# Hybrid layer: attention, two-tap S4D mixing and gated FFN, run twice

A Trainium2 kernel in raw Bass, and a series of changes to it. Each change is traced through the code, then its result is given.

Five engine programs run side by side, and named semaphores are all that orders them. After attention for eight token tiles, four FFN passes (`n` from 0 to 3, `M` = 6 channel blocks each) follow: passes 0 and 1 serve the first FFN of the two batches, passes 2 and 3 the second, with the S4D step between. In each pass PE transposes normalised rows into `BANK_H` (banks 4 and 5), ACT and DVE split them into `h_head` and `h_tail`, and PE multiplies them into the gate and up banks; ACT applies Silu, DVE fuses the two, and PE accumulates the down projection in `BANK_DOWN`. A guard, `void_beyond`, adds NaN to `down_scale_all` if a rounded weight exceeds `FP8_LARGEST`: PE sums the flags into column 0 of `BANK_H[0]` and DVE reads the sum. PE runs passes 0 to 2 in a `pe.Fori` loop and pass 3 after it.

## The inputs

The reference program's inputs, by name, type and shape:

~~~text
L0_attn_a_x: float32 [2, 512, 256]
L0_attn_a_qkv: float32 [256, 768]
L0_attn_a_o_proj: float32 [256, 256]
L0_attn_a_gamma: float32 [256]
L0_attn_a_beta: float32 [256]
L0_attn_b_D_param: float32 [256]
L0_attn_b_log_dt: float32 [256]
L0_attn_b_A_real_log: float32 [256, 8]
L0_attn_b_A_imag: float32 [256, 8]
L0_attn_b_C_re: float32 [256, 8]
L0_attn_b_C_im: float32 [256, 8]
L0_ffn_gate_w: float32 [256, 768]
L0_ffn_up_w: float32 [256, 768]
L0_ffn_down_w: float32 [768, 256]
L0_ffn_gate_scale: float32 [768]
L0_ffn_up_scale: float32 [768]
L0_ffn_down_scale: float32 [256]
~~~

## The kernel

This version passes the check below. Parts that the changes do not touch are left out, as marked.

~~~python
from contextlib import ExitStack
import numpy as np
import concourse.bass as bass
from concourse import mybir
F32 = mybir.dt.float32
F16 = mybir.dt.float16
BF16 = mybir.dt.bfloat16
U32 = mybir.dt.uint32
I32 = mybir.dt.int32
ALU = mybir.AluOpType
ACT = mybir.ActivationFunctionType
AX_X = mybir.AxisListType.X
P = 128
EPS = 1e-5
MASKED = -3.0e38
WARM_UP = 14
ROUND = 1.5 * 2.0**23
FP8_LARGEST = 464.0
LOG2E = float(np.float32(np.log2(np.e)))
LN2_HI = 0.693145751953125
LN2_LO = float(np.log(2.0) - LN2_HI)
TWO_PI = [6.28125, 0.0019340515136718750, float(2 * np.pi - 6.28125 - 0.0019340515136718750)]
PI_BELOW = float(np.nextafter(np.float32(np.pi), np.float32(0)))
def hybrid_layer(nc, x, qkv, o_proj, gamma, beta, d_param, log_dt, a_real_log, a_imag, c_re, c_im,
                 gate_w, up_w, down_w, gate_scale, up_scale, down_scale, out):
    B, S, H = x.shape
    KEY = qkv.shape[1] // 3
    I = gate_w.shape[1]
    N = a_imag.shape[1]
    T = S // P
    C = H // P
    M = I // P
    K = B * T
    HN = C * N
    assert KEY == H and C == 2 and T == 4 and B == 2 and H * 2 == 512
    ctx = ExitStack()
    with ctx:
        def sb(name, shape, dt=F32):
            return ctx.enter_context(nc.sbuf_tensor(name, shape, dt))
        def sem(name):
            return ctx.enter_context(nc.semaphore(name))
        x_in = sb("x_in", [P, K, H])
        x_plus = sb("x_plus", [P, K, H])
        x1 = sb("x1", [P, K, H])
        x2 = sb("x2", [P, K, H])
        x3 = x_plus
        x4 = x_in
        normed = sb("normed", [P, K, H])
# ... lines 49 to 72 left out
        largest = sb("largest", [P, 4])
        beyond = sb("beyond", [P, 4])
        down_scale_all = sb("down_scale_all", [P, H])
        ident = sb("ident", [P, P])
# ... lines 77 to 101 left out
        FUSED = 4
# ... lines 103 to 113 left out
        psum = ctx.enter_context(nc.psum_tensor("psum", [P, 8, 512], F32))
        taps_dram = nc.dram_tensor("taps_dram", (2, H), F32)
        x_loaded = [sem(f"x_loaded{n}") for n in range(K // 2)]
        q_loaded, k_loaded, v_loaded, wo_loaded = sem("q_loaded"), sem("k_loaded"), sem("v_loaded"), sem("wo_loaded")
        params_loaded, scales_loaded = sem("params_loaded"), sem("scales_loaded")
        a_loaded, c_loaded = sem("a_loaded"), sem("c_loaded")
        w_loaded = [sem("gate_loaded"), sem("up_loaded"), sem("down_loaded")]
        down_scale_loaded = sem("down_scale_loaded")
        taps_stored, taps_loaded, out_stored = sem("taps_stored"), sem("taps_loaded"), sem("out_stored")
        pool_step = sem("pool_step")
        ident_ready, consts_ready = sem("ident_ready"), sem("consts_ready")
        params_turned, params_ready = sem("params_turned"), sem("params_ready")
        scales_turned, scales_ready = sem("scales_turned"), sem("scales_ready")
        dve_step = sem("dve_step")
        stats_ready = [sem(f"stats_ready{n}") for n in range(4)]
        rstd_ready = [sem(f"rstd_ready{n}") for n in range(4)]
        shift_ready = [None] + [sem(f"shift_ready{n}") for n in (1, 2, 3)]
        z2_ready = sem("z2_ready")
        z_ready, z_turned = sem("z_ready"), sem("z_turned")
        xn_by_act, xn_by_dve = sem("xn_by_act"), sem("xn_by_dve")
        w_turned_pe, w_turned_ready = sem("w_turned_pe"), sem("w_turned_ready")
        wqk_made, wvo_made, wqk_ready, wvo_ready = sem("wqk_made"), sem("wvo_made"), sem("wqk_ready"), sem("wvo_ready")
        g_made, g_by_act, g_by_dve = sem("g_made"), sem("g_by_act"), sem("g_by_dve")
        v_made, v_by_act, v_by_dve = sem("v_made"), sem("v_by_act"), sem("v_by_dve")
        x_plus_ready = sem("x_plus_ready")
        scores_made, max_ready, probs_ready = sem("scores_made"), sem("max_ready"), sem("probs_ready")
        probs_turned, probs_cols_ready = sem("probs_turned"), sem("probs_cols_ready")
        attn_made, x1_ready = sem("attn_made"), sem("x1_ready")
        squares_ready, norms_made, norms_read = sem("squares_ready"), sem("norms_made"), sem("norms_read")
        x_plus_scales_ready = sem("x_plus_scales_ready")
        beyond_ready, beyond_summed = sem("beyond_ready"), sem("beyond_summed")
        fit_ready, bound_squared, bound_ready = sem("fit_ready"), sem("bound_squared"), sem("bound_ready")
        grid_ready, gate_up_ready, down_ready = sem("grid_ready"), sem("gate_up_ready"), sem("down_ready")
        h_ready = [sem("h_first_ready"), sem("h_second_ready")]
        h_turned, h_head_ready, h_tail_ready = sem("h_turned"), sem("h_head_ready"), sem("h_tail_ready")
        gate_made, up_made, gated_ready = sem("gate_made"), sem("up_made"), sem("gated_ready")
        fused_ready, f_head_ready = sem("fused_ready"), sem("f_head_ready")
        f_tail_by_pool, f_tail_by_dve = sem("f_tail_by_pool"), sem("f_tail_by_dve")
        down_made, down_read = sem("down_made"), sem("down_read")
        x2_by_pool, x2_by_dve, x3_ready, lag_ready, x4_by_pool, x4_by_dve = sem("x2_by_pool"), sem("x2_by_dve"), sem("x3_ready"), sem("lag_ready"), sem("x4_by_pool"), sem("x4_by_dve")
        tanh_in, tanh_out, trig_in, trig_out, magnitude_ready, taps_ready = sem("tanh_in"), sem("tanh_out"), sem("trig_in"), sem("trig_out"), sem("magnitude_ready"), sem("taps_ready")
        POOL_TAILS = (1, 3, 4)
        DVE_TAILS = tuple(m for m in range(M) if m not in POOL_TAILS)
        BANK_WT, BANK_WQK, BANK_WVO, BANK_PARAMS, BANK_SCALES, BANK_NORMS = [4, 5, 3], 2, 3, 7, 4, 5
        BANK_Z = [[0, 1], [4, 5]]
        BANK_G = [[6, 7], [0, 1]]
        BANK_V = [[2, 3], [4, 5]]
        BANK_S, BANK_PT, BANK_O = [6, 7], [2, 3], [0, 1]
        raws = (gate_raw, up_raw, down_raw)
        def flat(tensor):
            return tensor[:].rearrange("p c n -> p (c n)")
        BANK_H, BANK_GATE, BANK_UP, BANK_DOWN = [4, 5], [6, 2], [7, 3], [0, 1]
        x_tiles = x.rearrange("b (t p) h -> p (b t) h", p=P)
        out_tiles = out.rearrange("b (t p) h -> p (b t) h", p=P)
        tile_of = [(b, t) for b in range(B) for t in range(T)]
        block = ctx.enter_context(nc.Block())
        @block.sync
        def _(sp):
            def load_x(n):
                sp.dma_start(x_in[:, 2 * n:2 * n + 2, :], x_tiles[:, 2 * n:2 * n + 2, :]).then_inc(x_loaded[n], 16)
            def load_chunks(to, array, loaded):
                sp.dma_start(to, array.rearrange("(c p) n -> p c n", p=P)).then_inc(loaded, 16)
            def load_rows(to, vectors, loaded):
                at = 0
                for vector in vectors:
                    n = vector.shape[0] // P
                    sp.dma_start(to[at:at + n, :], vector.rearrange("(m p) -> m p", p=P)).then_inc(loaded, 16)
                    at += n
# ... lines 182 to 195 left out
            sp.wait_ge(taps_ready, 1)
            with nc.allow_non_contiguous_dma(reason="256 taps, one per partition"):
                for k in range(2):
                    sp.dma_start(taps_dram.ap()[k].rearrange("(c p) -> p c", p=P), taps[:, k, :]).then_inc(taps_stored, 16)
            sp.wait_ge(taps_stored, 32)
            sp.dma_start(taps_all[:], taps_dram.ap().partition_broadcast(P)).then_inc(taps_loaded, 16)
            def store(tiles):
                sp.dma_start(out_tiles[:, tiles, :], x4[:, tiles, :]).then_inc(out_stored, 16)
# ... lines 204 to 212 left out
        def _(pool):
            count = [0]
            def step(ins):
                count[0] += 1
                ins.then_inc(pool_step, 1)
                pool.wait_ge(pool_step, count[0])
# ... lines 219 to 222 left out
            def load_s4d(n, array, loaded):
                pool.dma_start(s4d_in[:, n, :].rearrange("p (c n) -> p c n", c=C),
                               array.rearrange("(c p) n -> p c n", p=P)).then_inc(loaded, 16)
            load_s4d(0, a_real_log, a_loaded)
            load_s4d(1, a_imag, a_loaded)
            def inverse_std(n, k, count=1, twice=False, negative_mean=False):
                pool.wait_ge(stats_ready[n], k + count)
                factor, eps = (1.0 + EPS, EPS * EPS) if twice else (1.0, EPS)
# ... lines 231 to 240 left out
            def mark(ins):
                count[0] += 1
                ins.then_inc(pool_step, 1)
            def settle():
                pool.wait_ge(pool_step, count[0])
            at = lambda n: s4d[:, n, 0:HN]
            omega, cr, ci, decay = s4d_in[:, 1, :], s4d_in[:, 2, :], s4d_in[:, 3, :], at(7)
            def product(n, left, right, op=ALU.mult):
                mark(pool.tensor_tensor(at(n), left, right, op))
# ... lines 250 to 301 left out
            for k in range(0, K, 2):
                inverse_std(0, k, 2, twice=True)
                if k == T - 2:
                    load_s4d(2, c_re, c_loaded)
# ... lines 306 to 334 left out
            for part in pieces:
                mark(pool.tensor_tensor(flat(down_q)[:, part], flat(down_raw)[:, part], grid[2][:, part], ALU.subtract))
            inverse_std(1, 0, 2, negative_mean=True)
            pool.wait_ge(bound_squared, 1)
            pool.tensor_tensor(bound[:, 4, :], bound[:, 3, :], pos_half[:], ALU.pow).then_inc(bound_ready, 1)
            taps_begin()
            inverse_std(1, 2, 2, negative_mean=True)
            pool.wait_ge(fit_ready, 1)
            for m in range(M):
                pool.tensor_scalar(down16[:, m, :], down_q[:, m, :], bound[:, 6, m:m + 1], 1.0, ALU.mult,
                                   ALU.mult).then_inc(down_ready, 1)
            inverse_std(1, T, 2, negative_mean=True)
            taps_middle()
            inverse_std(1, T + 2, 2, negative_mean=True)
            taps_end()
            def tail(n, m):
                pool.wait_ge(f_head_ready, M * n + m + 1)
                pool.tensor_tensor(f_tail[:, m, :], fused[:, m % FUSED, :], f_head[:, m, :],
                                   ALU.subtract).then_inc(f_tail_by_pool, 1)
            def residual(n, new, old, tiles, ready):
                for k in tiles:
                    pool.wait_ge(down_read, K * n + k + 1)
                    pool.tensor_tensor(new[:, k, :], scaled_down[:, k, :], old[:, k, :], ALU.add).then_inc(ready, 1)
            def lag_tap():
                pool.wait_ge(taps_loaded, 16)
                for t in range(T):
                    pool.wait_ge(z2_ready, t + 1)
                    mark(pool.tensor_tensor(x_lag[:, t, :], x_lag[:, t, :], taps_all[:, 1, :], ALU.mult))
            def add_lag(t):
                pool.tensor_tensor(x2_lag[:, t, :], x2[:, T + t, :], x_lag[:, t, :], ALU.add).then_inc(lag_ready, 1)
            for n in range(2 * B):
                first = T * (n - 1)
                if n in (1, 2):
# ... lines 368 to 376 left out
                    if n == 2:
                        add_lag(2)
                        add_lag(3)
                        tail(n, POOL_TAILS[0])
                    inverse_std(3, first, 2, negative_mean=True)
                    tail(n, POOL_TAILS[1])
                    inverse_std(3, first + 2, 2)
# ... lines 384 to 394 left out
        def _(act):
            def turned(w):
                act.wait_ge(w_turned_pe, w + 1)
                act.activation(w_turned[:, w, :, :].rearrange("p c n -> p (c n)"), psum[:, BANK_WT[w], :],
                               ACT.Copy).then_inc(w_turned_ready, 1)
            def xn_chunk(b):
                act.wait_ge(params_ready, 1)
                act.wait_ge(z_turned, C * b + 1)
                act.activation(xn_cols[:, b, 0, :], psum[:, BANK_Z[b][0], :], ACT.Identity, scale=gammas[:, 0:1],
                               bias=betas[:, 0:1]).then_inc(xn_by_act, 1)
            def g_part(b):
                act.wait_ge(g_made, C * b + 1)
                act.activation(g_cols[:, b, 0, :], psum[:, BANK_G[b][0], :], ACT.Copy,
                               scale=float(KEY) ** -0.5).then_inc(g_by_act, 1)
            def v_part(b):
                act.wait_ge(v_made, 2 * b + 1)
                act.activation(v_rows[:, b, 0:2, :].rearrange("p t n -> p (t n)"), psum[:, BANK_V[b][0], :],
                               ACT.Copy).then_inc(v_by_act, 1)
            turned(0)
            turned(1)
            xn_chunk(0)
            act.wait_ge(wqk_made, 1)
            act.activation(wqk[:].rearrange("p c n -> p (c n)"), psum[:, BANK_WQK, :], ACT.Copy).then_inc(wqk_ready, 1)
            act.wait_ge(tanh_in, 1)
            act.activation(s4d[:, 3, :], s4d[:, 2, :], ACT.Tanh, scale=0.5).then_inc(tanh_out, 1)
            turned(2)
            g_part(0)
            act.wait_ge(wvo_made, 1)
            act.activation(wvo[:].rearrange("p c n -> p (c n)"), psum[:, BANK_WVO, :], ACT.Copy).then_inc(wvo_ready, 1)
            xn_chunk(1)
            act.wait_ge(trig_in, 1)
# ... lines 426 to 429 left out
            act.wait_ge(scales_turned, 1)
            act.activation(scales[:], psum[:, BANK_SCALES, 0:2 * M], ACT.Copy).then_inc(scales_ready, 1)
            def square_weights(w):
                act.wait_ge(w_loaded[w], 16)
                act.activation(square[w][:], flat(raws[w]), ACT.Square).then_inc(squares_ready, 1)
            def add_norm(k):
                act.wait_ge(x_plus_scales_ready, 1)
                act.activation(x_plus[:, k, :], x_in[:, k, :], ACT.Identity, scale=one_rstd[:, k:k + 1],
                               bias=neg_mean_rstd[:, 0, k:k + 1]).then_inc(x_plus_ready, 1)
            def normalise(n, k, source):
                b, t = tile_of[k]
                act.wait_ge(shift_ready[n], k + 1 if n == 1 else 2 * b + t + 1)
                act.activation(h_rows[:, k % T, :], source[:, k, :], ACT.Identity, scale=rstd[:, n, k:k + 1],
                               bias=neg_mean_rstd[:, n, k:k + 1]).then_inc(h_ready[t // 2], 1)
            def exp_scores(k):
                W = P * (k % T + 1)
                act.wait_ge(max_ready, k + 1)
                if k >= 2:
                    act.wait_ge(probs_turned, k - 1)
                act.activation(probs[:, k % 2, 0:W], psum[:, BANK_S[k % 2], 0:W], ACT.Exp,
                               bias=neg_max[:, k:k + 1], accum_out=row_sum[:, k:k + 1]).then_inc(probs_ready, 1)
            def copy_probs(k):
                W = P * (k % T + 1)
                act.wait_ge(probs_turned, k + 1)
                if k >= 2:
                    act.wait_ge(attn_made, k - 1)
                act.activation(probs_cols[:, k % 2, 0:W], psum[:, BANK_PT[k % 2], 0:W],
                               ACT.Copy).then_inc(probs_cols_ready, 1)
            def copy_h(n):
                for c in range(C):
                    act.wait_ge(h_turned, C * n + c + 1)
                    act.activation(h_head[:, c, :], psum[:, BANK_H[c], :], ACT.Copy).then_inc(h_head_ready, 1)
            square_weights(0)
            exp_scores(0)
# ... lines 464 to 481 left out
            def gate(n, m):
                act.wait_ge(gate_made, M * n + m + 1)
                act.activation(gated[:, m % 2, :], psum[:, BANK_GATE[m % 2], :], ACT.Silu,
                               scale=gate_scales[:, m:m + 1]).then_inc(gated_ready, 1)
            for n in range(2 * B):
# ... lines 487 to 489 left out
                for m in range(M):
# ... lines 491 to 493 left out
                    act.activation(f_head[:, m, :], fused[:, m % FUSED, :], ACT.Copy).then_inc(f_head_ready, 1)
                    if n == 0 and m in (1, 2):
                        for k in range(T + 2 * (m - 1), T + 2 * m):
                            normalise(1, k, x1)
                    if n == 1 and m == 2:
                        for t in range(T):
                            act.wait_ge(shift_ready[2], t + 1)
                            act.activation(x_lag[:, t, :], x2[:, t, :], ACT.Identity, scale=rstd[:, 2, t:t + 1],
                                           bias=neg_mean_rstd[:, 2, t:t + 1]).then_inc(z2_ready, 1)
                    if n in (1, 2) and m == 3:
                        for k in range(T * (n - 1), T * (n - 1) + 2):
                            normalise(3, k, x3)
        @block.vector
        def _(dve):
            count = [0]
            def step(ins):
                count[0] += 1
                ins.then_inc(dve_step, 1)
                dve.wait_ge(dve_step, count[0])
            def mark(ins):
                count[0] += 1
                ins.then_inc(dve_step, 1)
            def settle():
                dve.wait_ge(dve_step, count[0])
            def tile_stats(n, tiles, source):
                for k in tiles:
                    mark(dve.bn_stats(stats[:, n, k, :], source[:, k, :]))
                settle()
                for k in tiles:
                    dve.bn_aggr(mean_var[:, n, k, :], stats[:, n, k, :]).then_inc(stats_ready[n], 1)
            def normalise(tiles):
                for k in tiles:
                    dve.wait_ge(rstd_ready[0], k + 1)
                    dve.tensor_scalar(normed[:, k, :], x_in[:, k, :], mean_var[:, 0, k, 0:1], rstd[:, 0, k:k + 1],
                                      ALU.subtract, ALU.mult).then_inc(z_ready, 1)
            def first_stats(b):
                for k in range(T * b, T * b + T, 2):
                    dve.wait_ge(x_loaded[k // 2], 16)
                    tile_stats(0, [k, k + 1], x_in)
            first_stats(0)
            normalise(range(T))
            dve.wait_ge(params_turned, 1)
            dve.tensor_copy(params[:], psum[:, BANK_PARAMS, 0:4 * C]).then_inc(params_ready, 1)
            def xn_chunk(b):
                dve.wait_ge(params_ready, 1)
                dve.wait_ge(z_turned, C * b + 2)
                dve.tensor_scalar(xn_cols[:, b, 1, :], psum[:, BANK_Z[b][1], :], gammas[:, 1:2], betas[:, 1:2],
                                  ALU.mult, ALU.add).then_inc(xn_by_dve, 1)
            def g_chunk(b):
                dve.wait_ge(g_made, C * b + 2)
                dve.tensor_scalar(g_cols[:, b, 1, :], psum[:, BANK_G[b][1], :], float(KEY) ** -0.5, None,
                                  ALU.mult).then_inc(g_by_dve, 1)
            def v_half(b):
                dve.wait_ge(v_made, 2 * b + 2)
                dve.tensor_copy(v_rows[:, b, 2:4, :].rearrange("p t n -> p (t n)"),
                                psum[:, BANK_V[b][1], :]).then_inc(v_by_dve, 1)
            W2 = HN + C
            st = lambda n, w=HN: s4d[:, n, 0:w]
# ... lines 552 to 574 left out
            def reduce_angle():
                step(dve.tensor_scalar(st(14), st(13), 1.0 / (2.0 * np.pi), ROUND, ALU.mult, ALU.add))
                step(dve.tensor_scalar(st(14), st(14), -ROUND, None, ALU.add))
                for part in TWO_PI:
                    step(dve.scalar_tensor_tensor(out=st(13), in0=st(14), scalar=-part, in1=st(13), op0=ALU.mult, op1=ALU.add))
                dve.tensor_scalar(st(9), st(13), -PI_BELOW, PI_BELOW, ALU.max, ALU.min).then_inc(trig_in, 1)
            def magnitude():
                w, a = s4d_in[:, 1, :], st(7)
                mark(dve.tensor_tensor(st(27), a, a, ALU.mult))
                mark(dve.tensor_tensor(st(28), w, w, ALU.mult))
                dve.wait_ge(trig_out, 1)
                step(dve.tensor_scalar(st(15), st(10), -1.0, 1.0, ALU.mult, ALU.add))
                mark(dve.reciprocal(st(16), st(15)))
                step(dve.tensor_tensor(st(28), st(27), st(28), ALU.add))
                dve.reciprocal(st(29), st(28))
                dve.scalar_tensor_tensor(out=st(17), in0=st(10), scalar=2.0, in1=st(16), op0=ALU.mult,
                                         op1=ALU.mult).then_inc(magnitude_ready, 1)
            def weight_grid(w):
                dve.wait_ge(w_loaded[w], 16)
                step(dve.tensor_scalar(grid[w][:].bitcast(U32), flat(raws[w]).bitcast(U32), 0x7F800000, None, ALU.bitwise_and))
                dve.tensor_scalar(grid[w][:], grid[w][:], 2.0**-6, 1.5 * 2.0**20, ALU.max, ALU.mult).then_inc(grid_ready, 1)
            def largest_weight(w):
                rounded = (gate16, up16, down_q)[w]
                mark(dve.tensor_reduce(largest[:, w:w + 1], flat(rounded), AX_X, ALU.max, apply_absolute_value=True))
            def mark_beyond():
                settle()
                step(dve.tensor_reduce(largest[:, 3:4], largest[:, 0:3], AX_X, ALU.max))
                dve.tensor_scalar(beyond[:, 0:1], largest[:, 3:4], FP8_LARGEST, None, ALU.is_gt).then_inc(beyond_ready, 1)
            def void_beyond():
                dve.wait_ge(beyond_summed, 1)
                step(dve.tensor_scalar(beyond[:, 1:2], psum[:, BANK_H[0], 0:1], 0.0, 3e38, ALU.is_gt, ALU.mult))
                step(dve.tensor_scalar(beyond[:, 2:3], beyond[:, 1:2], 3e38, None, ALU.mult))
                step(dve.tensor_tensor(beyond[:, 3:4], beyond[:, 2:3], beyond[:, 2:3], ALU.subtract))
                step(dve.tensor_scalar(down_scale_all[:], down_scale_all[:], beyond[:, 3:4], None, ALU.add))
            def read_norms():
                dve.wait_ge(norms_made, 1)
                mark(dve.tensor_scalar(bound[:, 0, :], psum[:, BANK_NORMS, 0:M], 2.26, 5e-4, ALU.mult, ALU.add))
                dve.tensor_scalar(bound[:, 1, :], psum[:, BANK_NORMS, M:2 * M], 2.26, 5e-4, ALU.mult,
                                  ALU.add).then_inc(norms_read, 1)
            def bound_gate_up():
                dve.wait_ge(norms_read, 1)
                dve.wait_ge(scales_ready, 1)
                mark(dve.tensor_tensor(bound[:, 2, :], gate_scales, up_scales, ALU.mult))
                settle()
                mark(dve.tensor_tensor(bound[:, 2, :], bound[:, 2, :], bound[:, 2, :], ALU.mult))
                mark(dve.tensor_tensor(bound[:, 1, :], bound[:, 1, :], bound[:, 0, :], ALU.mult))
                settle()
                dve.scalar_tensor_tensor(out=bound[:, 3, :], in0=bound[:, 1, :], scalar=65536.0, in1=bound[:, 2, :],
                                         op0=ALU.mult, op1=ALU.mult).then_inc(bound_squared, 1)
            def fit_powers():
                dve.wait_ge(bound_ready, 1)
                step(dve.tensor_scalar(bound[:, 5, :].bitcast(U32), bound[:, 4, :].bitcast(U32), 0x7F800000, None, ALU.bitwise_and))
                step(dve.tensor_scalar(bound[:, 6, :], bound[:, 5, :], 2.0**-80, 2.0**-14, ALU.max, ALU.mult))
                step(dve.reciprocal(bound[:, 7, :], bound[:, 6, :]))
                dve.tensor_tensor(up_scales_fit[:], up_scales, bound[:, 7, :], ALU.mult).then_inc(fit_ready, 1)
            def h_tails(n):
                for c in range(C):
                    dve.wait_ge(h_head_ready, C * n + c + 1)
                    dve.tensor_tensor(h_tail[:, c, :], psum[:, BANK_H[c], :], h_head[:, c, :],
                                      ALU.subtract).then_inc(h_tail_ready, 1)
            def row_max(k):
                dve.wait_ge(scores_made, k + 1)
                dve.tensor_reduce(neg_max[:, k:k + 1], psum[:, BANK_S[k % 2], 0:P * (k % T + 1)], AX_X, ALU.max,
                                  negate=True).then_inc(max_ready, 1)
            def attention_out(k):
                dve.wait_ge(probs_ready, k + 1)
                step(dve.reciprocal(inv_sum[:, k:k + 1], row_sum[:, k:k + 1]))
                dve.wait_ge(attn_made, k + 1)
                dve.wait_ge(x_plus_ready, k + 1)
                dve.scalar_tensor_tensor(out=x1[:, k, :], in0=psum[:, BANK_O[k % 2], 0:H], scalar=inv_sum[:, k:k + 1],
                                         in1=x_plus[:, k, :], op0=ALU.mult, op1=ALU.add).then_inc(x1_ready, 1)
                dve.wait_ge(x1_ready, k + 1)
                tile_stats(1, [k], x1)
# ... lines 648 to 676 left out
            def ffn_scale(j):
                k, t = j % K, j % T
                dve.wait_ge(down_made, j // 2 + 1)
                dve.tensor_tensor(scaled_down[:, k, :], psum[:, BANK_DOWN[t // 2], H * (t % 2):H * (t % 2) + H],
                                  down_scale_all[:], ALU.mult).then_inc(down_read, 1)
            def x2_stats(tiles):
                b, t = tile_of[tiles[0]]
                dve.wait_ge(x2_by_pool, 3 * b + (1 if t == 0 else 3))
                dve.wait_ge(x2_by_dve, b + 1)
                tile_stats(2, tiles, x2)
            def x3_stats(tiles):
                dve.wait_ge(x3_ready, tiles[-1] + 1)
                tile_stats(3, tiles, x3)
            def add_x1(k):
                dve.wait_ge(down_read, k + 1)
                dve.tensor_tensor(x2[:, k, :], scaled_down[:, k, :], x1[:, k, :], ALU.add).then_inc(x2_by_dve, 1)
            def s4d_begin(tiles):
                dve.wait_ge(taps_loaded, 16)
                for k in tiles:
                    mark(dve.scalar_tensor_tensor(out=normed[:, k, :], in0=x2[:, k, :], scalar=mean_var[:, 2, k, 0:1],
                                                  in1=taps_all[:, 0, :], op0=ALU.subtract, op1=ALU.mult))
            def s4d_end(tiles):
                settle()
                for k in tiles:
                    b, t = tile_of[k]
                    dve.wait_ge(rstd_ready[2], k + 1)
                    if b:
                        dve.wait_ge(lag_ready, t + 1)
                    dve.scalar_tensor_tensor(out=x3[:, k, :], in0=normed[:, k, :], scalar=rstd[:, 2, k:k + 1],
                                             in1=x2_lag[:, t, :] if b else x2[:, k, :], op0=ALU.mult,
                                             op1=ALU.add).then_inc(x3_ready, 1)
            def norm_rows(k):
                dve.wait_ge(rstd_ready[3], k + 1)
                dve.tensor_scalar(h_rows[:, k % T, :], x3[:, k, :], mean_var[:, 3, k, 0:1], rstd[:, 3, k:k + 1],
                                  ALU.subtract, ALU.mult).then_inc(h_ready[1], 1)
            def fuse(n, m):
                i = M * n + m
                dve.wait_ge(gated_ready, i + 1)
                dve.wait_ge(up_made, i + 1)
                if i >= FUSED and (m - FUSED) % M in POOL_TAILS:
                    dve.wait_ge(f_tail_by_pool, len(POOL_TAILS) * ((i - FUSED) // M) + POOL_TAILS.index((m - FUSED) % M) + 1)
                dve.scalar_tensor_tensor(out=fused[:, m % FUSED, :], in0=psum[:, BANK_UP[m % 2], :],
                                         scalar=up_scales_fit[:, m:m + 1], in1=gated[:, m % 2, :],
                                         op0=ALU.mult, op1=ALU.mult).then_inc(fused_ready, 1)
            def tail(n, m):
                dve.wait_ge(f_head_ready, M * n + m + 1)
                dve.tensor_tensor(f_tail[:, m, :], fused[:, m % FUSED, :], f_head[:, m, :],
                                  ALU.subtract).then_inc(f_tail_by_dve, 1)
            for n in range(2 * B):
                if n >= 1:
                    h_tails(n)
                    for j in range(T * (n - 1), T * n):
                        ffn_scale(j)
                if n in (1, 2):
                    tiles = list(range(T * (n - 1), T * n))
                    first, second = tiles[:2], tiles[2:]
                    add_x1(tiles[1])
                    x2_stats(first)
                    fuse(n, 0)
                    x2_stats(second)
                    fuse(n, 1)
                    tail(n, 0)
                    s4d_begin(first)
                    s4d_end(first)
                    fuse(n, 2)
                    x3_stats(first)
                    s4d_begin(second)
                    fuse(n, 3)
                    s4d_end(second)
                    tail(n, 2)
                    x3_stats(second)
                    fuse(n, 4)
                    fuse(n, 5)
                    for k in second:
                        norm_rows(k)
                    tail(n, 5)
                else:
                    for m in range(M):
                        fuse(n, m)
                        if m in DVE_TAILS:
                            tail(n, m)
                        if n == 0 and m == 3:
                            dve.wait_ge(gate_up_ready, 2)
                            largest_weight(0)
                        if n == 0 and m == 4:
                            largest_weight(1)
                        if n == 3 and m == 3:
                            void_beyond()
                    if n == 0:
                        dve.wait_ge(down_ready, M)
                        largest_weight(2)
                        mark_beyond()
            def add_x3(t):
                k = T + t
                dve.wait_ge(down_read, K + k + 1)
                dve.tensor_tensor(x4[:, k, :], scaled_down[:, k, :], x3[:, k, :], ALU.add).then_inc(x4_by_dve, 1)
            for t in (1, 3):
                ffn_scale(3 * T + t - 1)
                ffn_scale(3 * T + t)
                add_x3(t)
        @block.tensor
        def _(pe):
            def column(bank, start, width):
                return psum[:, bank, start:start + width]
            pe.wait_ge(ident_ready, 1)
            for n in range(WARM_UP):
                pe.transpose(column(BANK_NORMS, 0, P), ident[:], ident[:])
            def turn_w(w, loaded):
                pe.wait_ge(loaded, 16)
                for kc in range(C):
                    for c in range(C):
                        last = pe.transpose(column(BANK_WT[w], kc * H + c * P, P),
                                            qkv_sb[:, c, w * KEY + kc * P:w * KEY + kc * P + P], ident[:])
                last.then_inc(w_turned_pe, 1)
            def fold(bank, left, right):
                for c in range(C):
                    for kc in range(C):
                        last = pe.matmul(column(bank, c * H, H), w_turned[:, left, kc, c * P:c * P + P], right(kc),
                                         start=(kc == 0), stop=(kc == C - 1))
                return last
            def turn_z(b):
                for t in range(T):
                    pe.wait_ge(z_ready, T * b + t + 1)
                    for c in range(C):
                        turned = pe.transpose(column(BANK_Z[b][c], t * P, P), normed[:, T * b + t, c * P:c * P + P], ident[:])
                        if t == T - 1:
                            turned.then_inc(z_turned, 1)
            def make_g(b):
                pe.wait_ge(xn_by_act, b + 1)
                pe.wait_ge(xn_by_dve, b + 1)
                for j in range(C):
                    for c in range(C):
                        last = pe.matmul(column(BANK_G[b][j], 0, S), wqk[:, c, j * P:j * P + P], xn_cols[:, b, c, :],
                                         start=(c == 0), stop=(c == C - 1))
                    last.then_inc(g_made, 1)
            def make_v(b):
                for t in range(T):
                    for c in range(C):
                        last = pe.matmul(column(BANK_V[b][t // 2], H * (t % 2), H), xn_cols[:, b, c, t * P:t * P + P],
                                         wvo[:, c, :], start=(c == 0), stop=(c == C - 1))
                    if t % 2:
                        last.then_inc(v_made, 1)
# ... lines 819 to 832 left out
            def scores(k):
# ... lines 834 to 843 left out
                W = P * (i + 1)
                for j in range(C):
                    pe.matmul(column(BANK_S[k % 2], 0, W), g_cols[:, b, j, i * P:i * P + P], xn_cols[:, b, j, 0:W],
                              start=(j == 0), stop=(j == C - 1))
                pe.matmul(column(BANK_S[k % 2], i * P, P), ident16[:], mask[:], start=False, stop=True,
                          skip_group_check=True).then_inc(scores_made, 1)
            def turn_probs(k):
                pe.wait_ge(probs_ready, k + 1)
                if k == 0:
                    pe.wait_ge(v_by_act, 1)
                    pe.wait_ge(v_by_dve, 1)
                if k >= 2:
                    pe.wait_ge(probs_cols_ready, k - 1)
                for t in range(k % T + 1):
                    last = pe.transpose(column(BANK_PT[k % 2], t * P, P), probs[:, k % 2, t * P:t * P + P], ident[:])
                last.then_inc(probs_turned, 1)
# ... lines 860 to 871 left out
            def channel_norms():
                pe.wait_ge(squares_ready, 2)
                pe.wait_ge(v_by_dve, 2)
                for w in range(2):
                    for m in range(M):
                        for c in range(C):
                            last = pe.matmul(column(BANK_NORMS, M * w + m, 1), square[w][:, c * I + m * P:c * I + m * P + P],
                                             ones16[:, 0:1], start=(c == 0), stop=(c == C - 1))
                last.then_inc(norms_made, 1)
            def turn_h(n, half, first=False):
                pe.wait_ge(h_ready[half], n * 2 + 2)
                if not first:
                    pe.wait_ge(h_tail_ready, n * C)
                for c in range(C):
                    for t in (2 * half, 2 * half + 1):
                        last = pe.transpose(column(BANK_H[c], t * P, P), h_rows[:, t, c * P:c * P + P], ident[:])
                    if half == 1:
                        last.then_inc(h_turned, 1)
# ... lines 890 to 909 left out
            pe.wait_ge(norms_read, 1)
            turn_h(0, 0, first=True)
            turn_h(0, 1, first=True)
            attend(K - 1)
            pe.wait_ge(gate_up_ready, 2)
            def gate_up(n, m):
                for w, banks, made, read in ((gate16, BANK_GATE, gate_made, gated_ready), (up16, BANK_UP, up_made, fused_ready)):
                    if m >= 2:
                        pe.wait_ge(read, n * M + (m - 1))
                    for part, ready in ((h_head, h_head_ready), (h_tail, h_tail_ready)):
                        for c in range(C):
                            if m == 0 and w is gate16:
                                pe.wait_ge(ready, n * C + (c + 1))
                            last = pe.matmul(column(banks[m % 2], 0, S), w[:, c, m * P:m * P + P], part[:, c, :],
                                             start=(part is h_head and c == 0), stop=(part is h_tail and c == C - 1))
                    last.then_inc(made, 1)
            def down(n, m):
                if m in POOL_TAILS:
                    pe.wait_ge(f_tail_by_pool, n * len(POOL_TAILS) + (POOL_TAILS.index(m) + 1))
                else:
                    pe.wait_ge(f_tail_by_dve, n * len(DVE_TAILS) + (DVE_TAILS.index(m) + 1))
                pe.wait_ge(down_ready, m + 1)
                for t in range(T):
                    for part in (f_head, f_tail):
                        last = pe.matmul(column(BANK_DOWN[t // 2], H * (t % 2), H), part[:, m, t * P:t * P + P],
                                         down16[:, m, :], start=(m == 0 and t % 2 == 0 and part is f_head),
                                         stop=(m == M - 1 and part is f_tail), skip_group_check=True)
                    if m == M - 1 and t % 2:
                        last.then_inc(down_made, 1)
            LAG = 3
            def ffn_pass(n, sum_beyond=False):
                for m in range(M):
                    gate_up(n, m)
                    if sum_beyond and m == 1:
                        pe.wait_ge(beyond_ready, 1)
                        pe.matmul(column(BANK_H[0], 0, 1), ones[:], beyond[:, 0:1], start=True,
                                  stop=True).then_inc(beyond_summed, 1)
                    if m >= LAG:
                        down(n, m - LAG)
            with pe.Fori(0, 2 * B - 1) as n:
                ffn_pass(n)
                turn_h(n + 1, 0)
                down(n, M - 3)
                turn_h(n + 1, 1)
                down(n, M - 2)
                down(n, M - 1)
            ffn_pass(2 * B - 1, sum_beyond=True)
            for m in range(M - LAG, M):
                down(2 * B - 1, m)
_INS = ['x', 'qkv', 'o_proj', 'gamma', 'beta', 'd_param', 'log_dt', 'a_real_log', 'a_imag', 'c_re', 'c_im',
        'gate_w', 'up_w', 'down_w', 'gate_scale', 'up_scale', 'down_scale']
def kernel(L0_attn_a_x, L0_attn_a_qkv, L0_attn_a_o_proj, L0_attn_a_gamma, L0_attn_a_beta, L0_attn_b_D_param,
           L0_attn_b_log_dt, L0_attn_b_A_real_log, L0_attn_b_A_imag, L0_attn_b_C_re, L0_attn_b_C_im, L0_ffn_gate_w,
           L0_ffn_up_w, L0_ffn_down_w, L0_ffn_gate_scale, L0_ffn_up_scale, L0_ffn_down_scale):
    import concourse.bacc as bacc
    from concourse.bass_utils import run_bass_kernel_spmd
    given = (L0_attn_a_x, L0_attn_a_qkv, L0_attn_a_o_proj, L0_attn_a_gamma, L0_attn_a_beta, L0_attn_b_D_param,
             L0_attn_b_log_dt, L0_attn_b_A_real_log, L0_attn_b_A_imag, L0_attn_b_C_re, L0_attn_b_C_im, L0_ffn_gate_w,
             L0_ffn_up_w, L0_ffn_down_w, L0_ffn_gate_scale, L0_ffn_up_scale, L0_ffn_down_scale)
    nc = bacc.Bacc("TRN2", target_bir_lowering=False, num_devices=1)
    arrays, aps = {}, []
    for name, value in zip(_INS, given):
        array = np.ascontiguousarray(value)
        arrays[f"in_{name}"] = array
        aps.append(nc.dram_tensor(f"in_{name}", array.shape, mybir.dt.from_np(array.dtype), kind="ExternalInput").ap())
    out = nc.dram_tensor("out", arrays["in_x"].shape, F32, kind="ExternalOutput").ap()
    hybrid_layer(nc, *aps, out)
    result = run_bass_kernel_spmd(nc, [arrays], core_ids=[0])
    return result.results[0]["out"]
~~~

## The check

Each version is built for the chip and then run in the instruction-level simulator with its race detector on. The run must end, and the outputs must be finite and agree with the reference within bounds. A version can fail by a data race (a PSUM bank conflict among them), a semaphore race, a deadlock, NaN or inf, wrong values, a read of memory that it has not written, or a refusal by the build. The simulator fills memory that was never written with NaN and refuses most reads of bytes that still belong to an earlier tile.

## Change 1, to the kernel above

~~~diff
--- before.py
+++ after.py
@@ -744,6 +744,8 @@
                     fuse(n, 3)
                     s4d_end(second)
                     tail(n, 2)
+                    if n == 2:
+                        void_beyond()
                     x3_stats(second)
                     fuse(n, 4)
                     fuse(n, 5)
@@ -760,8 +762,6 @@
                             largest_weight(0)
                         if n == 0 and m == 4:
                             largest_weight(1)
-                        if n == 3 and m == 3:
-                            void_beyond()
                     if n == 0:
                         dve.wait_ge(down_ready, M)
                         largest_weight(2)
@@ -937,23 +937,24 @@
                     if m == M - 1 and t % 2:
                         last.then_inc(down_made, 1)
             LAG = 3
-            def ffn_pass(n, sum_beyond=False):
+            def ffn_pass(n):
                 for m in range(M):
                     gate_up(n, m)
-                    if sum_beyond and m == 1:
+                    if n == 2 and m == 1:
                         pe.wait_ge(beyond_ready, 1)
                         pe.matmul(column(BANK_H[0], 0, 1), ones[:], beyond[:, 0:1], start=True,
                                   stop=True).then_inc(beyond_summed, 1)
                     if m >= LAG:
                         down(n, m - LAG)
-            with pe.Fori(0, 2 * B - 1) as n:
+            for n in range(2 * B):
                 ffn_pass(n)
+                if n == 2 * B - 1:
+                    break
                 turn_h(n + 1, 0)
                 down(n, M - 3)
                 turn_h(n + 1, 1)
                 down(n, M - 2)
                 down(n, M - 1)
-            ffn_pass(2 * B - 1, sum_beyond=True)
             for m in range(M - LAG, M):
                 down(2 * B - 1, m)
 _INS = ['x', 'qkv', 'o_proj', 'gamma', 'beta', 'd_param', 'log_dt', 'a_real_log', 'a_imag', 'c_re', 'c_im',
~~~

The change moves the `void_beyond` call and the PE matmul feeding it from the last FFN pass to pass 2, and replaces `pe.Fori` with a Python loop. Two things are to be checked: whether `void_beyond` reads `psum[:, BANK_H[0], 0:1]` before `turn_h(3, 0)` overwrites it, and whether every semaphore count in the unrolled passes matches what the other engines reach.

`turn_h(3, 0)` writes `BANK_H[0]`, bank 4, once `h_ready[0]` is 8 and `h_tail_ready` is 6. The first comes from ACT's `normalise(3, k, x3)` for tiles 4 and 5, fed by `x3_stats(first)`; the second from `h_tails(2)` at the head of DVE's pass 2. The furthest DVE work that PE awaits before it is in `down(2, 2)`: `f_tail_by_dve` at 2·3 + 2 = 8, raised by `tail(2, 2)`.

`void_beyond()` stands directly behind that `tail`. Its read of `psum[:, BANK_H[0], 0:1]` raises `dve_step`, and no wait on PE's way to `turn_h(3, 0)` depends on it. The transposes can therefore write bank 4 while DVE reads it, on all 128 partitions. The Trainium skill's PSUM page says that two engines on one bank and quadrant collide, with no arbitration.

The counts agree: four `ffn_pass` calls bring `gate_made` and `up_made` to 24, the `break` skips a fifth `turn_h`, and the closing loop issues `down(3, 3)` to `down(3, 5)`. The unordered read of bank 4 decides.

Verdict: it fails with a data race.

Result: the version failed with a data race.

~~~text
PsumBankConflict: PSUM bank conflict (core 0): PE WRITE(psum) and the earlier DVE READ(psum) both use PSUM bank 4, partitions 0-31, and nothing orders them: the earlier instruction is DVE instruction #208 and engine PE is only synchronized with DVE instructions through #207. Two engines may not access one 2048-byte PSUM bank within the same 32-partition quadrant at the same time, reads included and whether or not their bytes overlap (here partitions 0-127 on DVE and 0-127 on PE): the bank is one single-ported RAM per partition and the hardware does not arbitrate. On trn2 the NEFF runs to completion and NRT reports TRAINIUM_NC_ERROR_TYPE_PSUM_COLLISION (NRT_EXEC_COMPLETED_WITH_ERR, code 1004), a colliding read can return corrupted data and a colliding Activation or DVE write is mostly dropped; measured for every pairing of a PE write, an Activation read or write and a DVE read or write in one block, clean across quadrants and across banks. Order the two with a semaphore wait, or put them on different banks. (neuron-cc's scheduler fences such pairs, in a pass concourse does not run; Tile serializes the accesses to each PSUM bank.)
[cut]
~~~

## Change 2, to the kernel above

~~~diff
--- before.py
+++ after.py
@@ -141,7 +141,7 @@
         attn_made, x1_ready = sem("attn_made"), sem("x1_ready")
         squares_ready, norms_made, norms_read = sem("squares_ready"), sem("norms_made"), sem("norms_read")
         x_plus_scales_ready = sem("x_plus_scales_ready")
-        beyond_ready, beyond_summed = sem("beyond_ready"), sem("beyond_summed")
+        beyond_ready, beyond_summed, beyond_read = sem("beyond_ready"), sem("beyond_summed"), sem("beyond_read")
         fit_ready, bound_squared, bound_ready = sem("fit_ready"), sem("bound_squared"), sem("bound_ready")
         grid_ready, gate_up_ready, down_ready = sem("grid_ready"), sem("gate_up_ready"), sem("down_ready")
         h_ready = [sem("h_first_ready"), sem("h_second_ready")]
@@ -602,7 +602,9 @@
                 dve.tensor_scalar(beyond[:, 0:1], largest[:, 3:4], FP8_LARGEST, None, ALU.is_gt).then_inc(beyond_ready, 1)
             def void_beyond():
                 dve.wait_ge(beyond_summed, 1)
-                step(dve.tensor_scalar(beyond[:, 1:2], psum[:, BANK_H[0], 0:1], 0.0, 3e38, ALU.is_gt, ALU.mult))
+                dve.tensor_scalar(beyond[:, 1:2], psum[:, BANK_H[0], 0:1], 0.0, 3e38, ALU.is_gt,
+                                  ALU.mult).then_inc(beyond_read, 1)
+                dve.wait_ge(beyond_read, 1)
                 step(dve.tensor_scalar(beyond[:, 2:3], beyond[:, 1:2], 3e38, None, ALU.mult))
                 step(dve.tensor_tensor(beyond[:, 3:4], beyond[:, 2:3], beyond[:, 2:3], ALU.subtract))
                 step(dve.tensor_scalar(down_scale_all[:], down_scale_all[:], beyond[:, 3:4], None, ALU.add))
@@ -744,6 +746,8 @@
                     fuse(n, 3)
                     s4d_end(second)
                     tail(n, 2)
+                    if n == 2:
+                        void_beyond()
                     x3_stats(second)
                     fuse(n, 4)
                     fuse(n, 5)
@@ -760,8 +764,6 @@
                             largest_weight(0)
                         if n == 0 and m == 4:
                             largest_weight(1)
-                        if n == 3 and m == 3:
-                            void_beyond()
                     if n == 0:
                         dve.wait_ge(down_ready, M)
                         largest_weight(2)
@@ -937,23 +939,26 @@
                     if m == M - 1 and t % 2:
                         last.then_inc(down_made, 1)
             LAG = 3
-            def ffn_pass(n, sum_beyond=False):
+            def ffn_pass(n):
                 for m in range(M):
                     gate_up(n, m)
-                    if sum_beyond and m == 1:
+                    if n == 2 and m == 1:
                         pe.wait_ge(beyond_ready, 1)
                         pe.matmul(column(BANK_H[0], 0, 1), ones[:], beyond[:, 0:1], start=True,
                                   stop=True).then_inc(beyond_summed, 1)
                     if m >= LAG:
                         down(n, m - LAG)
-            with pe.Fori(0, 2 * B - 1) as n:
+            for n in range(2 * B):
                 ffn_pass(n)
+                if n == 2 * B - 1:
+                    break
+                if n == 2:
+                    pe.wait_ge(beyond_read, 1)
                 turn_h(n + 1, 0)
                 down(n, M - 3)
                 turn_h(n + 1, 1)
                 down(n, M - 2)
                 down(n, M - 1)
-            ffn_pass(2 * B - 1, sum_beyond=True)
             for m in range(M - LAG, M):
                 down(2 * B - 1, m)
 _INS = ['x', 'qkv', 'o_proj', 'gamma', 'beta', 'd_param', 'log_dt', 'a_real_log', 'a_imag', 'c_re', 'c_im',
~~~

The change moves `void_beyond` and its PE matmul to pass 2, unrolls the PE loop, and adds a `beyond_read` semaphore that PE awaits before `turn_h(3, 0)`. Two things are to be checked: whether `beyond_read` orders the DVE read of `BANK_H[0]` before the transposes that overwrite it, and whether DVE reaches `void_beyond` without needing PE work placed behind that wait.

The only PSUM read in `void_beyond` is its first `tensor_scalar`, which now raises `beyond_read` when it completes. PE passes `pe.wait_ge(beyond_read, 1)` before the first transpose of `turn_h(3, 0)`, so that read of bank 4 has ended when the bank is rewritten. On the other side, `gate_up(2, 0)` awaits `h_head_ready` 6 and `h_tail_ready` 6, so ACT and DVE have left bank 4 before the flag matmul, and `beyond_summed` orders the read after it. DVE's own wait on `beyond_read` covers `beyond[:, 1:2]`.

PE issues the flag matmul at `m == 1` of pass 2; `beyond_ready` was raised in DVE's pass 0. DVE's last `fuse` before the call is `fuse(2, 3)`, which needs `up_made` 16 from `gate_up(2, 3)`. That in turn awaits counts of 14, met by `gate(2, 1)` and `fuse(2, 1)`. `ffn_scale(4)` to `ffn_scale(7)` use `down_made` 3 and 4 from pass 1. Behind PE's new wait stand `turn_h(3, ...)` and `down(2, 3)` to `down(2, 5)`, whose products DVE takes up in pass 3. No circle forms.

Verdict: it passes the check.

Result: the version passed the check.

## Change 3, on top of change 2

~~~diff
--- before.py
+++ after.py
@@ -764,6 +764,8 @@
                             largest_weight(0)
                         if n == 0 and m == 4:
                             largest_weight(1)
+                        if n == 3 and m == 3:
+                            void_beyond()
                     if n == 0:
                         dve.wait_ge(down_ready, M)
                         largest_weight(2)
~~~

The change adds a second call of `void_beyond`, in pass 3 after `m == 3`, while the call in pass 2 stays. Two things are to be checked: whether `psum[:, BANK_H[0], 0:1]` still holds the sum of `beyond` when the second call reads it, and whether the waits on `beyond_summed` and `beyond_read` at 1 order the second call's accesses.

In the version it starts from, PE forms the flag sum once, at `n == 2 and m == 1`, and then `turn_h(3, 0)` transposes `h_rows[:, 0, 0:128]` into columns 0 to 127 of `BANK_H[0]`. By `m == 3` of pass 3, `h_tails(3)` has awaited `h_head_ready` 8, so those transposes are done and PE writes the bank no more. Column 0 holds features 0 to 127 of one normalised row, values of both signs. Where one is positive, `ALU.is_gt` yields 1 and `beyond[:, 1:2]` becomes 3e38. The next instruction multiplies by 3e38 again, which overflows fp32 to inf in `beyond[:, 2:3]`, and inf minus inf is NaN.

`beyond_summed` and `beyond_read` both stand at 1 from the first call, so neither wait holds the second. The reread of `beyond[:, 1:2]` thus has no semaphore behind its write, which the Trainium skill's VectorE page calls unsafe on the same engine. That is a second fault; the false sum enters one instruction earlier, and `beyond` turns non-finite from it.

Verdict: it produces NaN or inf.

Result: the version produced NaN or inf.

~~~text
NonfiniteError: beyond has 68 nonfinite elements, 53.125%
~~~
